# A change to a kernel

A Trainium2 kernel in raw Bass. Each change is traced through the code before it is run; then its result is given, and at the end why.

## The inputs

From the reference program:

~~~python
kernel_name = 'mk_adj_resnorm_d4_adj_r2_69b877'
~~~

The reference program's inputs, by name, type and shape:

~~~text
x: float32 [16, 512, 128]
adj: float32 [16, 512, 512]
L0_gnn_W: float32 [7, 144, 128]
L0_gnn_W_edges: float32 [7, 16]
L0_gnn_b: float32 [512, 128]
L1_gnn_bn1_gamma: float32 [128]
L1_gnn_bn1_beta: float32 [128]
L1_gnn_bn1_mean: float32 [128]
L1_gnn_bn1_var: float32 [128]
L1_gnn_w1: float32 [128, 128]
L1_gnn_b1: float32 [128]
L1_gnn_bn2_gamma: float32 [128]
L1_gnn_bn2_beta: float32 [128]
L1_gnn_bn2_mean: float32 [128]
L1_gnn_bn2_var: float32 [128]
L1_gnn_w2: float32 [128, 128]
L1_gnn_b2: float32 [128]
L1_gnn_w_skip: float32 [128, 128]
L1_gnn_b_skip: float32 [128]
L2_gnn_eps: float32 [1]
L2_gnn_W1: float32 [128, 256]
L2_gnn_b1: float32 [256]
L2_gnn_W2: float32 [256, 128]
L2_gnn_b2: float32 [128]
L3_gnn_w_se: float32 [3, 128]
L3_gnn_b_se: float32 [3]
L3_gnn_conv1_w: float32 [128, 128, 1]
L3_gnn_bn1_g: float32 [128]
L3_gnn_bn1_b: float32 [128]
L3_gnn_bn1_m: float32 [128]
L3_gnn_bn1_v: float32 [128]
L3_gnn_conv2_w: float32 [128, 128, 17]
L3_gnn_bn2_g: float32 [128]
L3_gnn_bn2_b: float32 [128]
L3_gnn_bn2_m: float32 [128]
L3_gnn_bn2_v: float32 [128]
L3_gnn_w_msg: float32 [128, 128]
L3_gnn_b_msg: float32 [128]
L3_gnn_w_ih: float32 [384, 256]
L3_gnn_b_ih: float32 [384]
L3_gnn_w_hh: float32 [384, 128]
L3_gnn_b_hh: float32 [384]
~~~

## The kernel

This version passes the check below. Parts that the changes do not touch are left out, as marked.

~~~python
from contextlib import ExitStack
import numpy as np
import concourse.bass as bass
from concourse import mybir
F32 = mybir.dt.float32
F16 = mybir.dt.float16
BF16 = mybir.dt.bfloat16
I32 = mybir.dt.int32
ALU = mybir.AluOpType
ACT = mybir.ActivationFunctionType
AX_X = mybir.AxisListType.X
P = 128
B, N, C = 16, 512, 128
T = N // P
NREL = 7
REL = 16
TAPS, PAD = 17, 8
HALF = N // 2
HPAD = HALF + PAD
SX = 16.0
SW = 256.0
SE = 1024.0
DOWN = 1.0 / SW
LRELU = 0.3
LN_EPS = 1e-5
RSQRT_SEED = 1597463007.0
HALF_SEED = RSQRT_SEED - 2 ** 22
QUAD, ROW_AT, COL_AT, ONE_AT = 32, 0, 16, 20
BLOCKS = [0, 1, 3, 4, 2, 5, 6]
WCOLS = {}
# ... lines 31 to 37 left out
NW = _at
NRAW = WCOLS["tap_sums"][0]
NFRONT = WCOLS["gcn2"][1]
BCOLS = {"gcn1": (0, 2 * C), "gcn2": (2 * C, 3 * C), "msg": (3 * C, 4 * C), "se": (4 * C, 4 * C + 4)}
NB = 4 * C + 4
VEC_VAR, VEC_GAMMA, VEC_BETA, VEC_MEAN, VEC_B1, VEC_EPS, VEC_IH, VEC_HH = 0, 4, 8, 12, 16, 18, 19, 22
NV = 25
MASK_ROW, LESS_ROW, MASK_COL, LESS_COL, MASK_ONE, LESS_ONE, LESS_BOTH, LESS_SECOND = range(8)
NM = 8
KD = 36
KD_RIGHT = 64
def row_masks():
    m = np.zeros((P, NM), np.float32)
    for t in range(T):
        for first, count, mask, less in ((ROW_AT, 4, MASK_ROW, LESS_ROW), (COL_AT, 4, MASK_COL, LESS_COL),
                                         (ONE_AT, 2, MASK_ONE, LESS_ONE)):
            for j in range(count):
                m[QUAD * t + first + j, mask] = SW
                m[QUAD * t + first + j, less] = -1.0 if j % 2 else 0.0
    m[:, LESS_BOTH] = m[:, LESS_ROW] + m[:, LESS_ONE]
    m[1, LESS_SECOND] = -1.0
    return m
def adj_resnorm(nc, x, xT, adj, adjT, weights, edge_w, edge_f, bias_rows, vecs, gin_b2, rel_b, ident, masks,
                bn_eps, out):
    ctx = ExitStack()
    with ctx:
        def sb(name, shape, dt=F32):
            return ctx.enter_context(nc.sbuf_tensor(name, shape, dt))
        def sem(name):
            return ctx.enter_context(nc.semaphore(name))
# ... lines 68 to 80 left out
        bn_shift = sb("bn_shift", [P, 4])
        bn_tmp = sb("bn_tmp", [P, 4])
# ... lines 83 to 90 left out
        ident_f = sb("ident_f", [P, P])
        ident_h = sb("ident_h", [P, P], F16)
        ident_b = sb("ident_b", [P, P], BF16)
        diagonal = sb("diagonal", [P, P])
# ... lines 95 to 143 left out
        x3T = sb("x3T", [P, N])
        x3T_hi, x3T_lo = sb("x3T_hi", [P, N], F16), sb("x3T_lo", [P, N], F16)
# ... lines 146 to 180 left out
        pa = ctx.enter_context(nc.psum_tensor("pa", [P, 4, N], F32))
        pb = ctx.enter_context(nc.psum_tensor("pb", [P, 2, N], F32))
        pc = ctx.enter_context(nc.psum_tensor("pc", [P, 2, N], F32))
        dist_bank = [pc[:, 0], pb[:, 0], pc[:, 0], pb[:, 0]]
        hidden_bank, input_bank, reset_bank, update_bank = pc[:, 1], pc[:, 0], pb[:, 0], pb[:, 1]
        def tiles(bank):
            return bank.rearrange("p (t c) -> p t c", t=T)
# ... lines 188 to 218 left out
        dve_step = sem("dve_step")
        pool_step = sem("pool_step")
        def W(name, lo=0, width=None):
            a, b = WCOLS[name]
            b = b if width is None else a + lo + width
            return w_hi[:, a + lo:b], w_lo[:, a + lo:b]
        class Counts:
            def __init__(self, eng, i):
# ... lines 227 to 239 left out
                self.prev_in, self.prev_a, self.prev_b, self.prev_c, self.prev_d = (at[k] for k in (1, 0, -1, -2, -3))
        def run(iteration, eng, prologue=None):
            if prologue is not None:
                prologue()
            for i in range(4):
                iteration(i)
            with eng.Fori(4, B - 1) as i:
                iteration(i)
            for i in range(B - 1, B + 3):
                iteration(i)
        block = ctx.enter_context(nc.Block())
        @block.sync
        def _(sp):
# ... lines 253 to 256 left out
            def prologue():
                sp.dma_start(at_in[:], adjT[0].rearrange("(t p) m -> p t m", p=P)).then_inc(s["at_loaded"], 16)
                sp.dma_start(x_in[:], x[0].rearrange("(t p) c -> p t c", p=P)).then_inc(s["x_loaded"], 16)
                sp.dma_start(xT_in[:], xT[0]).then_inc(s["x_loaded"], 16)
                sp.dma_start(a_in[:], adj[0].rearrange("(t p) m -> p t m", p=P)).then_inc(s["a_loaded"], 16)
                sp.dma_start(w_raw[:, 0:NFRONT], weights[:, 0:NFRONT]).then_inc(s["w_front_loaded"], 16)
                sp.dma_start(bias_sb, bias_rows).then_inc(s["biases_loaded"], 16)
                sp.dma_start(rel_b_sb[:], rel_b).then_inc(s["biases_loaded"], 16)
                sp.dma_start(gin_b2_sb[:], gin_b2).then_inc(s["biases_loaded"], 16)
                sp.dma_start(w_raw[:, NFRONT:], weights[:, NFRONT:]).then_inc(s["w_back_loaded"], 16)
            def iteration(i):
# ... lines 268 to 279 left out
                if c.has_b:
                    if c.again_b:
                        sp.wait_ge(kern_done[T - 1], c.prev_b)
                    else:
                        sp.wait_ge(s["ranks_done"], 3)
                    sp.dma_start(at_keep[:], adjT[i - 1].rearrange("(t p) m -> p t m", p=P))\
                        .then_inc(s["at_kept"], 16)
# ... lines 287 to 292 left out
        def _(pool):
# ... lines 294 to 303 left out
            pool.wait_ge(s["vecs_loaded"], 4 * 16)
            nc.gpsimd.tensor_copy(ident_h[:], ident_f[:]).then_inc(s["consts_set"], 1)
            nc.gpsimd.tensor_copy(ident_b[:], ident_f[:]).then_inc(s["consts_set"], 1)
            pool.wait_ge(s["biases_loaded"], 3 * 16)
            steps = [0]
            def step(ins):
                steps[0] += 1
                return ins.then_inc(pool_step, 1)
            def lo_part(dst, src, hi):
                return nc.gpsimd.tensor_tensor(dst, src, hi, ALU.subtract)
# ... lines 314 to 403 left out
            def prologue():
                pool.wait_ge(s["x_hi_done"], 1)
                nc.gpsimd.tensor_tensor(x_bias[:], x_in[:], rel_b_sb[:], ALU.add).then_inc(s["x_bias_done"], 1)
                a, b = WCOLS["conv2"]
                taps = w_raw[:, a + C:b].rearrange("p (j e c) -> p j e c", e=2, c=C)
                pool.wait_ge(s["w_back_loaded"], 16)
                pool.wait_ge(s["edge_psum"], NREL)
                nc.gpsimd.tensor_tensor(tap_sums.rearrange("p (j c) -> p j c", c=C), taps[:, :, 1], taps[:, :, 0],
                                        ALU.add).then_inc(s["tap_sums_done"], 1)
            run(iteration, pool, prologue)
        @block.scalar
        def _(act):
            def weights_hi_rest():
                act.wait_ge(s["w_back_loaded"], 16)
                nc.scalar.activation(w_hi[:, NFRONT:NRAW], w_raw[:, NFRONT:], ACT.Copy, scale=SW)
                act.wait_ge(s["tap_sums_done"], 1)
                nc.scalar.activation(w_hi[:, NRAW:], tap_sums, ACT.Copy, scale=SW).then_inc(s["w_hi_done"], 1)
            def hi_from(dst, src, scale=DOWN):
                return nc.scalar.activation(dst, src, ACT.Copy, scale=scale)
            def adjacency(src, hi, way, node_tiles):
                for t in node_tiles:
                    ins = nc.scalar.activation(hi[:, t], src[:, t], ACT.Copy, scale=SW,
                                               accum_out=sums[:, 2 * t + way:2 * t + way + 1])
                return ins
            def normalize(k, src, dst):
                for t in range(T):
                    ins = nc.scalar.activation(dst[:, t], src[:, t], ACT.Identity, scale=rstd[k][:, t:t + 1],
                                               bias=shift[k][:, t:t + 1])
                return ins
            def distance_exp(t, c):
                act.wait_ge(dist_psum[t], c.n_c)
                if t >= 2:
                    act.wait_ge(kern_done[t - 2], c.n_c)
                nc.scalar.activation(expd[:, t % 2], dist_bank[t], ACT.Exp, bias=feat[:, t, 3:4])\
                    .then_inc(exp_done[t], 1)
            def kernel_hi(t, c):
                act.wait_ge(kern_done[t], c.n_c)
                hi_from(kern_hi[:, t], kern[:, t], 1.0).then_inc(kern_hi_done[t], 1)
            def iteration(i):
                c = Counts(act, i)
                loaded = 16 * c.n_in if isinstance(i, int) else act.snap(i * 16 + 32)
                loaded_x = 32 * c.n_in if isinstance(i, int) else act.snap(i * 32 + 64)
                if c.has_a:
                    act.wait_ge(s["ax_psum"], c.n_a)
                    hi_from(ax_hi[:], pa[:, 0]).then_inc(s["ax_hi_done"], 1)
                if c.has_c:
                    act.wait_ge(s["x3T_psum"], c.n_c)
                    hi_from(x3T[:], pb[:, 0], 1.0).then_inc(s["x3T_done"], 1)
                    hi_from(x3T_hi[:], pb[:, 0], 1.0).then_inc(s["x3T_hi_done"], 1)
                if c.has_a:
                    act.wait_ge(s["atx_psum"], c.n_a)
                    hi_from(atx_hi[:], pa[:, 1]).then_inc(s["atx_hi_done"], 1)
                    act.wait_ge(s["sum_psum"], c.n_a)
                    hi_from(sum_rows[:], pa[:, 2].bitcast(F16)[:, 0:P], 1.0).then_inc(s["sum_rows_done"], 1)
                if c.has_c:
                    act.wait_ge(s["conv1_psum"], c.n_c)
                    nc.scalar.activation(h1[:, 0:2].rearrange("p e u -> p u e"),
                                         pc[:, 0].rearrange("p (u e) -> p u e", e=2), ACT.Relu,
                                         scale=conv1_scale[:], bias=conv1_shift[:]).then_inc(s["h1_done"], 1)
                if c.has_in:
                    act.wait_ge(s["sum_psum"], c.prev_in)
                    act.wait_ge(s["a_loaded"], loaded)
                    adjacency(a_in, a_hi, 0, range(0, 2))
                if c.has_b:
                    act.wait_ge(s["p2_psum"], c.n_b)
                    hi_from(p2_hi[:], pb[:, 0]).then_inc(s["p2_hi_done"], 1)
                    act.wait_ge(s["diag_sum_done"], c.n_b)
                    for k in range(2):
                        ins = hi_from(diag_hi[k], diag_sum[:, 2 * k:2 * k + 2], 1.0)
                    ins.then_inc(s["diag_hi_done"], 1)
                if c.has_c:
                    act.wait_ge(s["h1_sum_done"], c.n_c)
                    hi_from(h1_hi[:, :, PAD // 2:PAD // 2 + HALF], h1, 1.0).then_inc(s["h1_hi_done"], 1)
                if c.has_in:
                    adjacency(a_in, a_hi, 0, range(2, T)).then_inc(s["a_hi_done"], 1)
                if c.has_c:
                    act.wait_ge(s["featT_psum"], c.n_c)
                    hi_from(left_rows[:], pc[:, 0].bitcast(BF16)[0:KD, 0:N], 1.0).then_inc(s["left_done"], 1)
                if c.has_b:
                    act.wait_ge(s["gcn2_psum"], c.n_b)
                    nc.scalar.activation(relu_part[:], tiles(pb[:, 1]), ACT.Relu, scale=(1.0 - LRELU) * DOWN)\
                        .then_inc(s["relu2_done"], 1)
                if c.has_in:
                    act.wait_ge(s["x_loaded"], loaded_x)
                    hi_from(x_hi[:], x_in[:], SX).then_inc(s["x_hi_done"], 1)
                if c.has_c:
                    distance_exp(0, c)
# ... lines 491 to 494 left out
                if c.has_in:
                    act.wait_ge(rel_psum[T - 1], c.prev_in)
                    hi_from(xT_hi[:], xT_in[:], SX).then_inc(s["xT_hi_done"], 1)
                if c.has_c:
                    distance_exp(2, c)
# ... lines 500 to 503 left out
                if c.has_b:
                    act.wait_ge(norm_done[1], c.n_b)
                    normalize(1, y2, x2).then_inc(s["x2_done"], 1)
                    act.wait_ge(s["x2_done"], c.n_b)
                    hi_from(x2_hi[:], x2[:], 1.0).then_inc(s["x2_hi_done"], 1)
                if c.has_c:
                    kernel_hi(2, c)
                    act.wait_ge(s["msg_done"], c.n_c)
                    hi_from(msg_hi[:], msg, 1.0).then_inc(s["msg_hi_done"], 1)
                if c.has_a:
                    act.wait_ge(norm_done[0], c.n_a)
                    normalize(0, y1, x1).then_inc(s["x1_done"], 1)
                    act.wait_ge(s["x1_done"], c.n_a)
                    hi_from(x1_hi[:], x1[:], 1.0).then_inc(s["x1_hi_done"], 1)
                if c.has_c:
                    kernel_hi(3, c)
                    if c.again_c:
                        act.wait_ge(s["y4_done"], c.prev_c)
                    hi_from(x3_true[:], x3T[:], 1.0 / SX).then_inc(s["x3_true_done"], 1)
                if c.has_c:
                    act.wait_ge(s["conv_sum_done"], c.n_c)
                    nc.scalar.activation(xc.rearrange("p (u e) -> p e u", e=2), conv_sum, ACT.Relu,
                                         bias=conv2_shift[:]).then_inc(s["xc_done"], 1)
                    act.wait_ge(s["xc_done"], c.n_c)
                    hi_from(xc_hi[:], xc, 1.0).then_inc(s["xc_hi_done"], 1)
                if c.has_b:
                    act.wait_ge(s["agg_psum"], c.n_b)
                    hi_from(agg_hi[:], pb[:, 0]).then_inc(s["agg_hi_done"], 1)
                if c.has_a:
                    act.wait_ge(s["p1_psum"], c.n_a)
                    hi_from(p1_hi[:], pa[:, 2]).then_inc(s["p1_hi_done"], 1)
                if c.has_in:
                    act.wait_ge(s["bt_done"], c.prev_in)
# ... lines 537 to 557 left out
                if c.has_a:
                    act.wait_ge(s["g1_done"], c.n_a)
                    hi_from(g1_hi[:], g1, 1.0).then_inc(s["g1_hi_done"], 1)
                if c.has_c:
                    act.wait_ge(s["nmp_psum"], c.n_c)
                    hi_from(nmp_hi[:], pc[:, 0], 1.0 / SE).then_inc(s["nmp_hi_done"], 1)
                    act.wait_ge(s["hidden_psum"], c.n_c)
                    nc.scalar.activation(hidden_n[:], hidden_bank, ACT.Identity, bias=hidden_bias[:])\
# ... lines 566 to 585 left out
            def prologue():
                act.wait_ge(s["at_loaded"], 16)
                for k in range(2):
                    adjacency(at_in, at_hi, 1, range(2 * k, 2 * k + 2)).then_inc(at_hi_done[k], 1)
                act.wait_ge(s["x_loaded"], 2 * 16)
                hi_from(x_hi[:], x_in[:], SX).then_inc(s["x_hi_done"], 1)
                hi_from(xT_hi[:], xT_in[:], SX).then_inc(s["xT_hi_done"], 1)
                act.wait_ge(s["a_loaded"], 16)
                adjacency(a_in, a_hi, 0, range(T)).then_inc(s["a_hi_done"], 1)
                act.wait_ge(s["weights_folded"], 1)
                nc.scalar.activation(w_hi[:, 0:NFRONT], w_raw[:, 0:NFRONT], ACT.Copy, scale=SW)\
                    .then_inc(s["w_hi_done"], 1)
            run(iteration, act, prologue)
        @block.vector
        def _(dve):
            v = nc.vector
            steps = [0]
            def step(ins):
                steps[0] += 1
                ins.then_inc(dve_step, 1)
                return steps[0]
            def rsqrt(dst, src, tmp, gain):
                step(v.tensor_scalar(dst.bitcast(I32), src.bitcast(I32), -0.5, RSQRT_SEED, ALU.mult, ALU.add))
                for k in range(3):
                    dve.wait_ge(dve_step, steps[0])
                    step(v.scalar_tensor_tensor(out=tmp, in0=dst, scalar=-0.5, in1=dst, op0=ALU.mult, op1=ALU.mult))
                    dve.wait_ge(dve_step, steps[0])
                    step(v.tensor_tensor(tmp, tmp, src, ALU.mult))
                    dve.wait_ge(dve_step, steps[0])
                    step(v.scalar_tensor_tensor(out=dst, in0=tmp, scalar=1.5, in1=dst, op0=ALU.add, op1=ALU.mult))
                if gain != 1.0:
                    dve.wait_ge(dve_step, steps[0])
                    step(v.tensor_scalar(dst, dst, gain, None, ALU.mult))
# ... lines 619 to 641 left out
            step(v.tensor_scalar(gate_bias[:], gate_bias[:], 0.5, None, ALU.mult))
            step(v.tensor_scalar(hidden_bias[:], vec[:, VEC_HH + 2:VEC_HH + 3], SX * SW, None, ALU.mult))
            step(v.tensor_scalar(gin_b1[:], vec[:, VEC_B1:VEC_B1 + 2], SX, None, ALU.mult))
            v.tensor_copy(bn_tmp[:, 0:1], bn_shift[:, 0:1]).then_inc(s["vectors_done"], 1)
            dve.wait_ge(s["consts_set"], 8)
            def place(dst, cols, less, rows=P):
                step(v.scalar_tensor_tensor(out=dst, in0=rows_hi[0:rows, cols], scalar=mask_sb[0:rows, less:less + 1],
                                            in1=rows_f[0:rows, cols], op0=ALU.mult, op1=ALU.add))
            def round_rows(width):
                dve.wait_ge(dve_step, steps[0])
                step(v.tensor_copy(rows_hi[:, 0:width], rows_f[:, 0:width]))
                dve.wait_ge(dve_step, steps[0])
            def mask(k):
                return mask_sb[:, k:k + 1]
            def to_own_partitions(dst, width):
                dve.wait_ge(dve_step, steps[0])
                for t in range(T):
                    own = slice(QUAD * t, QUAD * (t + 1))
                    step(v.tensor_copy(dst[own, t], rank_all[own, 0:width]))
                dve.wait_ge(dve_step, steps[0])
            def relation_rows():
                dve.wait_ge(s["edge_psum"], NREL)
                step(v.tensor_scalar(rows_f[:, 0:2 * C], pc[:, 0, 0:2 * C], mask(MASK_ROW), None, ALU.mult))
                step(v.tensor_scalar(rows_f[:, 2 * C:4 * C], pc[:, 0, 2 * C:4 * C], mask(MASK_COL), None, ALU.mult))
                step(v.tensor_scalar(rows_f[:, 4 * C:NREL * C], pc[:, 1, 0:3 * C], mask(MASK_ONE), None, ALU.mult))
                round_rows(NREL * C)
            def prepare_weights():
                dve.wait_ge(s["rank_psum"], 1)
                a, b = WCOLS["gcn1"]
                step(v.tensor_scalar(w_raw[:, a:b], w_raw[:, a:b], bn_scale[:, 0:1], None, ALU.mult))
                a, b = WCOLS["gcn2"]
                v.tensor_scalar(w_raw[:, a:b], w_raw[:, a:b], bn_scale[:, 1:2], None, ALU.mult)\
                    .then_inc(s["weights_folded"], 1)
                place(rank_all[:, 0:2 * C], slice(0, 2 * C), LESS_ROW)
                place(rank_all[:, 2 * C:4 * C], slice(2 * C, 4 * C), LESS_COL)
                place(rank_all[:, 4 * C:], slice(4 * C, NREL * C), LESS_ONE)
                to_own_partitions(rank_rel, NREL * C)
                dve.wait_ge(s["w_hi_done"], 1)
                step(v.scalar_tensor_tensor(out=w_lo[:, 0:NFRONT], in0=w_raw[:, 0:NFRONT], scalar=SW,
                                            in1=w_hi[:, 0:NFRONT], op0=ALU.mult, op1=ALU.subtract))
                dve.wait_ge(s["biases_loaded"], 3 * 16)
                step(v.tensor_scalar(gin_b2_sb[:], gin_b2_sb[:], SX, None, ALU.mult))
                step(v.tensor_scalar(rows_b[:], bias_sb[:, 0:3 * C], mask(MASK_ONE), None, ALU.mult))
                dve.wait_ge(dve_step, steps[0])
                step(v.scalar_tensor_tensor(out=rows_f[:, 0:3 * C], in0=pb[:, 0, 0:3 * C], scalar=mask(MASK_ROW),
                                            in1=rows_b[:], op0=ALU.mult, op1=ALU.add))
                round_rows(3 * C)
                place(rank_all[:, 0:3 * C], slice(0, 3 * C), LESS_BOTH)
                to_own_partitions(rank_gcn, 3 * C)
                dve.wait_ge(dve_step, steps[0])
                v.tensor_copy(bn_tmp[:, 1:2], bn_shift[:, 0:1]).then_inc(s["ranks_done"], 1)
                step(v.tensor_scalar(bn_tmp[:, 3:4], vec[:, VEC_EPS:VEC_EPS + 1], SW, SW, ALU.mult, ALU.add))
                dve.wait_ge(dve_step, steps[0])
                v.tensor_scalar(diagonal[:], ident_f[:], bn_tmp[:, 3:4], None, ALU.mult).then_inc(s["ranks_done"], 1)
            def layer3_biases():
                step(v.tensor_scalar(rows_f[:, 0:C + 4], bias_sb[:, BCOLS["msg"][0]:BCOLS["se"][1]], SW, None, ALU.mult))
                round_rows(C + 4)
                place(rank_msg[:], slice(0, C + 4), LESS_SECOND, 2)
                dve.wait_ge(dve_step, steps[0])
                v.tensor_copy(bn_tmp[:, 2:3], bn_shift[:, 0:1]).then_inc(s["ranks_done"], 1)
            def weights_lo():
                dve.wait_ge(s["w_hi_done"], 2)
                step(v.scalar_tensor_tensor(out=w_lo[:, NFRONT:NRAW], in0=w_raw[:, NFRONT:], scalar=SW,
                                            in1=w_hi[:, NFRONT:NRAW], op0=ALU.mult, op1=ALU.subtract))
                step(v.scalar_tensor_tensor(out=w_lo[:, NRAW:], in0=tap_sums, scalar=SW, in1=w_hi[:, NRAW:],
                                            op0=ALU.mult, op1=ALU.subtract))
                dve.wait_ge(dve_step, steps[0])
                dve.wait_ge(s["consts_set"], 10)
                v.tensor_copy(bn_tmp[:, 0:1], bn_shift[:, 0:1]).then_inc(s["w_lo_done"], 1)
            def lo_from(dst, src, hi, scale=DOWN):
                return v.scalar_tensor_tensor(out=dst, in0=src, scalar=scale, in1=hi, op0=ALU.mult,
                                              op1=ALU.subtract)
            def norm_stats(k, src, src_scale):
                for t in range(T):
# ... lines 716 to 720 left out
                halved = step(v.tensor_scalar(half_var[k][:], mean_var[k][:, :, 1], LN_EPS * src_scale * src_scale,
                                              0.5, ALU.add, ALU.mult))
                step(v.tensor_scalar(minus_mean[k][:], mean_var[k][:, :, 0], -1.0, None, ALU.mult))
                dve.wait_ge(dve_step, halved)
                return v.tensor_scalar(rstd[k][:].bitcast(I32), half_var[k][:].bitcast(I32), -0.5, HALF_SEED,
                                       ALU.mult, ALU.add)
            def x_lo_part(n):
                dve.wait_ge(s["x_hi_done"], n)
                lo_from(x_lo[:], x_in[:], x_hi[:], SX).then_inc(s["x_lo_done"], 1)
            def xT_lo_part(n):
                dve.wait_ge(s["xT_hi_done"], n)
                lo_from(xT_lo[:], xT_in[:], xT_hi[:], SX).then_inc(s["xT_lo_done"], 1)
            def adjacency_lo(n):
                dve.wait_ge(s["a_hi_done"], n)
                lo_from(a_lo[:], a_in[:], a_hi[:], SW).then_inc(s["a_lo_done"], 1)
            def adjacencyT_lo(k, n):
                half = slice(2 * k, 2 * k + 2)
                dve.wait_ge(at_hi_done[k], n)
                ins = lo_from(at_lo[:, half], at_in[:, half], at_hi[:, half], SW)
                if k == 0:
                    step(ins)
                else:
                    ins.then_inc(s["at_lo_done"], 1)
# ... lines 744 to 746 left out
            def sums_hi():
                return step(v.tensor_scalar(sum_parts[:, :, 0], sums_twice, SX / SW, None, ALU.mult))
            def sums_lo():
                return v.scalar_tensor_tensor(out=sum_parts[:, :, 1], in0=sums_twice, scalar=SX / SW,
                                              in1=sum_parts[:, :, 0], op0=ALU.mult, op1=ALU.subtract)
            def prologue():
                adjacencyT_lo(0, 1)
# ... lines 754 to 765 left out
            def iteration(i):
                c = Counts(dve, i)
                kept = 16 * c.n_c if isinstance(i, int) else dve.snap(i * 16 - 16)
                def relation_max(t):
                    f = 2 if t % 2 == 0 else 0
                    seven = pa[:, f:f + 2].rearrange("p b n -> p (b n)")[:, 0:NREL * C]
                    dve.wait_ge(rel_psum[t], c.n_a)
                    v.tensor_reduce(rel_max[:, t], seven.rearrange("p (r c) -> p c r", r=NREL), AX_X, ALU.max)\
                        .then_inc(rel_read[t], 1)
                def kernel_tile(t):
                    dve.wait_ge(exp_done[t], c.n_c)
                    if t == 0:
                        dve.wait_ge(s["at_kept"], kept)
                    v.scalar_tensor_tensor(out=kern[:, t], in0=expd[:, t % 2], scalar=SE, in1=at_keep[:, t],
                                           op0=ALU.mult, op1=ALU.mult).then_inc(kern_done[t], 1)
                if c.has_a:
                    dve.wait_ge(s["ax_hi_done"], c.n_a)
                    lo_from(ax_lo[:], pa[:, 0], ax_hi[:]).then_inc(s["ax_lo_done"], 1)
                if c.has_c:
                    dve.wait_ge(s["x3T_hi_done"], c.n_c)
                    v.tensor_tensor(x3T_lo[:], x3T[:], x3T_hi[:], ALU.subtract).then_inc(s["x3T_lo_done"], 1)
                if c.has_c:
                    dve.wait_ge(s["feat_psum"], c.n_c)
                    pf = pb[:, 1, 0:4 * T].rearrange("p (t d) -> p t d", t=T)
                    v.tensor_scalar(feat[:, :, 0:3], pf[:, :, 0:3], 2.0 / (SX * SW), None, ALU.mult)\
                        .then_inc(s["feat_read"], 1)
                    dve.wait_ge(s["feat_read"], c.n_c)
                    step(v.scalar_tensor_tensor(out=feat_sq[:], in0=feat[:, :, 0:3], scalar=-0.25,
                                                in1=feat[:, :, 0:3], op0=ALU.mult, op1=ALU.mult))
                    dve.wait_ge(dve_step, steps[0])
                    step(v.tensor_reduce(feat[:, :, 3], feat_sq[:], AX_X, ALU.add))
                    dve.wait_ge(dve_step, steps[0])
                    step(v.tensor_copy(feat_parts[:, :, 0], feat[:]))
                    dve.wait_ge(dve_step, steps[0])
                    step(v.tensor_tensor(feat_rest[:], feat[:], feat_parts[:, :, 0], ALU.subtract))
                    dve.wait_ge(dve_step, steps[0])
                    step(v.tensor_copy(feat_parts[:, :, 1], feat_rest[:]))
                    dve.wait_ge(dve_step, steps[0])
                    step(v.tensor_tensor(feat_parts[:, :, 2], feat_rest[:], feat_parts[:, :, 1], ALU.subtract))
                    dve.wait_ge(dve_step, steps[0])
                    right = feat_cols[:, :, KD_RIGHT:KD_RIGHT + KD].rearrange("p t (a q) -> p t a q", a=3)
                    step(v.tensor_copy(right, feat_parts[:].rearrange("p t b d -> p t (b d)").unsqueeze(2)
                                       .to_broadcast([P, T, 3, 12])))
                    left = feat_cols[:, :, 0:KD].rearrange("p t (a b d) -> p t a b d", a=3, b=3)
                    for a in range(3):
                        ins = v.tensor_scalar(left[:, :, a, :, 0:3],
                                              feat_parts[:, :, a, 0:3].unsqueeze(2).to_broadcast([P, T, 3, 3]),
                                              0.5, None, ALU.mult)
                    ins.then_inc(s["feat_cols_done"], 1)
                if c.has_a:
                    dve.wait_ge(s["atx_hi_done"], c.n_a)
                    lo_from(atx_lo[:], pa[:, 1], atx_hi[:]).then_inc(s["atx_lo_done"], 1)
                if c.has_b:
                    dve.wait_ge(s["p2_hi_done"], c.n_b)
                    lo_from(p2_lo[:], pb[:, 0], p2_hi[:]).then_inc(s["p2_lo_done"], 1)
                if c.has_a:
                    relation_max(0)
                if c.has_c:
                    dve.wait_ge(s["featT_psum"], c.n_c)
                    v.tensor_copy(right_rows[:], pc[:, 0].bitcast(BF16)[KD_RIGHT:KD_RIGHT + KD, 0:N])\
                        .then_inc(s["right_done"], 1)
                if c.has_a:
                    relation_max(1)
                if c.has_b:
                    dve.wait_ge(s["relu2_done"], c.n_b)
                    v.scalar_tensor_tensor(out=gcn2_out[:], in0=tiles(pb[:, 1]), scalar=LRELU * DOWN,
                                           in1=relu_part[:], op0=ALU.mult, op1=ALU.add).then_inc(s["gcn2_done"], 1)
                if c.has_a:
# ... lines 834 to 843 left out
                if c.has_a:
                    dve.wait_ge(s["x_bias_done"], c.n_a)
                    dve.wait_ge(rel_read[T - 1], c.n_a)
                    v.scalar_tensor_tensor(out=y1[:], in0=rel_max[:], scalar=1.0 / (SX * SW), in1=x_bias[:],
                                           op0=ALU.mult, op1=ALU.add).then_inc(s["y1_done"], 1)
                    dve.wait_ge(s["y1_done"], c.n_a)
                    norm_stats(0, y1, 1.0).then_inc(seed_done[0], 1)
                if c.has_a and not c.again_a:
                    weights_lo()
                if c.has_c:
                    kernel_tile(2)
                    kernel_tile(3)
                if c.has_b:
                    dve.wait_ge(s["x2_hi_done"], c.n_b)
                    v.tensor_tensor(x2_lo[:], x2[:], x2_hi[:], ALU.subtract).then_inc(s["x2_lo_done"], 1)
                if c.has_c:
                    even_psum, sum_psum, odd_psum = pc[:, 1, 0:HALF], pc[:, 1, HALF:N], pa[:, 3]
                    x3_parity = x3T[:].rearrange("p (u e) -> p e u", e=2)
                    dve.wait_ge(s["conv2_psum"], c.n_c)
                    even_first = step(v.scalar_tensor_tensor(out=conv_sum[:, 0], in0=even_psum, scalar=conv2_scale[:],
                                                             in1=x3_parity[:, 0], op0=ALU.mult, op1=ALU.add))
                    step(v.scalar_tensor_tensor(out=conv_sum[:, 1], in0=sum_psum, scalar=conv2_scale[:],
                                                in1=x3_parity[:, 1], op0=ALU.mult, op1=ALU.add))
                    dve.wait_ge(dve_step, steps[0])
                    step(v.scalar_tensor_tensor(out=conv_sum[:, 1], in0=even_psum, scalar=conv2_minus[:],
                                                in1=conv_sum[:, 1], op0=ALU.mult, op1=ALU.add))
                if c.has_in and c.has_c:
                    x_lo_part(c.n_in)
                    xT_lo_part(c.n_in)
                if c.has_c:
                    dve.wait_ge(s["conv2_odd_psum"], c.n_c)
                    dve.wait_ge(dve_step, even_first)
# ... lines 876 to 881 left out
                if c.has_a:
                    dve.wait_ge(s["x1_hi_done"], c.n_a)
                    v.tensor_tensor(x1_lo[:], x1[:], x1_hi[:], ALU.subtract).then_inc(s["x1_lo_done"], 1)
                if c.has_in:
                    if not c.has_c:
                        x_lo_part(c.n_in)
                        xT_lo_part(c.n_in)
                    adjacency_lo(c.n_in)
                if c.has_b:
                    dve.wait_ge(s["agg_hi_done"], c.n_b)
                    lo_from(agg_lo[:], pb[:, 0], agg_hi[:]).then_inc(s["agg_lo_done"], 1)
                if c.has_a:
                    if not c.again_a:
                        layer3_biases()
                    if c.again_a:
                        dve.wait_ge(s["agg_psum"], c.prev_a)
                    step(v.tensor_copy(bt_hi[:], at_hi[:]))
# ... lines 899 to 976 left out
        def _(pe):
            def product(dst, left, right, start, stop, skip=False):
                (lh, ll), (rh, rl) = left, right
                nc.tensor.matmul(dst, lh, rh, start=start, stop=False, skip_group_check=skip)
                nc.tensor.matmul(dst, lh, rl, start=False, stop=False, skip_group_check=skip)
                return nc.tensor.matmul(dst, ll, rh, start=False, stop=stop, skip_group_check=skip)
            def over_nodes(dst, left, right):
                for t in range(T):
                    last = product(dst, (left[0][:, t], left[1][:, t]), (right[0][:, t], right[1][:, t]),
                                   start=(t == 0), stop=t == T - 1)
                return last
            def nodes(pair, t):
                return pair[0][:, t * P:(t + 1) * P], pair[1][:, t * P:(t + 1) * P]
            A, AT, BT = (a_hi, a_lo), (at_hi, at_lo), (bt_hi, bt_lo)
# ... lines 991 to 995 left out
            def shift_products():
                pe.wait_ge(s["vectors_done"], 1)
                pe.wait_ge(s["w_front_loaded"], 16)
                a, b = WCOLS["gcn1"]
                nc.tensor.matmul(pb[:, 0, 0:2 * C], shift_bc[:, 0], w_raw[:, a:b], start=True, stop=True)
                a, b = WCOLS["gcn2"]
                nc.tensor.matmul(pb[:, 0, 2 * C:3 * C], shift_bc[:, 1], w_raw[:, a:b], start=True, stop=True)\
                    .then_inc(s["rank_psum"], 1)
            def iteration(i):
                c = Counts(pe, i)
                def adjacency_x():
                    pe.wait_ge(s["at_lo_done"], c.n_a)
                    pe.wait_ge(s["x_lo_done"], c.n_a)
                    if c.again_a:
                        pe.wait_ge(s["gcn1_free"], c.prev_a)
                    over_nodes(pa[:, 0], (x_hi, x_lo), AT).then_inc(s["ax_psum"], 1)
                    if not c.again_a:
                        shift_products()
                def adjacencyT_x():
                    pe.wait_ge(s["a_lo_done"], c.n_a)
                    over_nodes(pa[:, 1], (x_hi, x_lo), A).then_inc(s["atx_psum"], 1)
                    pe.wait_ge(s["consts_set"], 10)
                    pe.wait_ge(s["sum_cols_done"], c.n_a)
                    nc.tensor.transpose(pa[:, 2].bitcast(F16)[:, 0:P], sum_cols[:], ident_h[:])\
                        .then_inc(s["sum_psum"], 1)
                def relations(t):
# ... lines 1022 to 1030 left out
                    if t >= 2:
                        pe.wait_ge(rel_read[t - 2], c.n_a)
                    if t == 0 and not c.again_a:
                        pe.wait_ge(s["w_hi_done"], 1)
                        pe.wait_ge(s["ranks_done"], 1)
                    nc.tensor.matmul(pa[:, f], sum_rows[:], rank_rel[:, t, 0:4 * C], start=True, stop=False)
                    product(pa[:, f, 0:2 * C], nodes((ax_hi, ax_lo), t), W("rel", 0, 2 * C), False, False)
                    product(pa[:, f, 2 * C:4 * C], nodes((atx_hi, atx_lo), t), W("rel", 2 * C, 2 * C), False, True)
                    nc.tensor.matmul(pa[:, f + 1, 0:3 * C], sum_rows[:], rank_rel[:, t, 4 * C:], start=True,
                                     stop=False)
                    product(pa[:, f + 1, 0:3 * C], nodes((xT_hi, xT_lo), t), W("rel", 4 * C, 3 * C), False, True)\
                        .then_inc(rel_psum[t], 1)
                def gcn_p1():
                    pe.wait_ge(s["x1_lo_done"], c.n_a)
                    over_nodes(pa[:, 2], (x1_hi, x1_lo), AT).then_inc(s["p1_psum"], 1)
                def gcn_first():
                    pe.wait_ge(s["p1_lo_done"], c.n_a)
                    for t in range(T):
                        dst = pa[:, t // 2, (t % 2) * 2 * C:(t % 2 + 1) * 2 * C]
                        nc.tensor.matmul(dst, sum_rows[:], rank_gcn[:, t, 0:2 * C], start=True, stop=False)
                        last = product(dst, nodes((p1_hi, p1_lo), t), W("gcn1"), False, True)
                        if t % 2:
                            last.then_inc(gcn1_psum[t // 2], 1)
                def gcn_p2():
                    pe.wait_ge(s["g1_lo_done"], c.n_b)
                    if not c.again_b:
                        pe.wait_ge(s["ranks_done"], 3)
                        pe.wait_ge(s["w_lo_done"], 1)
                    pe.wait_ge(s["bt_done"], c.n_b)
                    if c.has_c:
                        pe.wait_ge(s["x3T_hi_done"], c.n_c)
                    over_nodes(pb[:, 0], (g1_hi, g1_lo), BT).then_inc(s["p2_psum"], 1)
                def gcn_second():
                    pe.wait_ge(s["p2_lo_done"], c.n_b)
                    if c.has_c:
                        pe.wait_ge(s["feat_read"], c.n_c)
                    for t in range(T):
                        dst = tiles(pb[:, 1])[:, t]
                        nc.tensor.matmul(dst, sum_rows_b[:], rank_gcn[:, t, 2 * C:], start=True, stop=False)
                        last = product(dst, nodes((p2_hi, p2_lo), t), W("gcn2"), False, True)
                    last.then_inc(s["gcn2_psum"], 1)
                def gin_aggregate():
                    pe.wait_ge(s["x2_lo_done"], c.n_b)
                    if c.has_c:
                        pe.wait_ge(exp_done[T - 1], c.n_c)
                    pe.wait_ge(s["diag_done"], c.n_b)
                    over_nodes(pb[:, 0], (x2_hi, x2_lo), BT).then_inc(s["agg_psum"], 1)
                def gin_hidden():
                    pe.wait_ge(s["agg_lo_done"], c.n_b)
                    for k in range(2):
                        product(pb[:, 1 - k], W("gin1", k * C, C), (agg_hi[:], agg_lo[:]), True, True)\
                            .then_inc(hid_psum[k], 1)
                def gin_out():
                    pe.wait_ge(s["hid_lo_done"], c.n_b)
                    for t in range(T):
                        dst = tiles(pb[:, 1])[:, t]
                        product(dst, nodes((hid_hi[:, 0], hid_lo[:, 0]), t), W("gin2", 0, C), True, False)
                        last = product(dst, nodes((hid_hi[:, 1], hid_lo[:, 1]), t), W("gin2", C, C), False, True)
                    last.then_inc(s["gin_psum"], 1)
                def transpose_x3():
                    pe.wait_ge(s["x3_done"], c.n_c)
                    if c.again_c:
                        pe.wait_ge(s["reset_done"], c.prev_c)
                    for t in range(T):
                        last = nc.tensor.transpose(pb[:, 0, t * P:(t + 1) * P], x3[:, t], ident_f[:])
                    last.then_inc(s["x3T_psum"], 1)
                def conv1():
                    pe.wait_ge(s["x3T_lo_done"], c.n_c)
                    if c.again_c:
                        pe.wait_ge(s["n_pre_done"], c.prev_c)
                    product(pc[:, 0], W("conv1"), (x3T_hi[:], x3T_lo[:]), True, True).then_inc(s["conv1_psum"], 1)
                def features():
                    if c.again_c:
                        pe.wait_ge(s["update_done"], c.prev_c)
                    for t in range(T):
                        dst = pb[:, 1, 4 * t:4 * t + 4]
                        nc.tensor.matmul(dst, ones2[:], rank_msg[:, C:C + 4], start=True, stop=False)
                        last = product(dst, nodes((x3T_hi, x3T_lo), t), W("se"), False, True)
                    last.then_inc(s["feat_psum"], 1)
                def feature_rows():
                    pe.wait_ge(s["feat_cols_done"], c.n_c)
                    pe.wait_ge(s["h1_done"], c.n_c)
                    for t in range(T):
                        last = nc.tensor.transpose(pc[:, 0].bitcast(BF16)[:, t * P:(t + 1) * P], feat_cols[:, t],
                                                   ident_b[:])
                    last.then_inc(s["featT_psum"], 1)
                def distances(t):
                    if t == 0:
                        pe.wait_ge(s["left_done"], c.n_c)
                        pe.wait_ge(s["right_done"], c.n_c)
                    if t == 1 and c.has_b:
                        pe.wait_ge(s["p2_lo_done"], c.n_b)
                    if t >= 2:
                        pe.wait_ge(exp_done[t - 2], c.n_c)
                    nc.tensor.matmul(dist_bank[t], left_rows[:, t * P:(t + 1) * P], right_rows[:], start=True,
                                     stop=True).then_inc(dist_psum[t], 1)
                def messages():
                    pe.wait_ge(exp_done[2], c.n_c)
                    for t in range(T):
                        dst = tiles(pc[:, 0])[:, t]
                        nc.tensor.matmul(dst, ones2[:], rank_msg[:, 0:C], start=True, stop=False)
                        last = product(dst, nodes((x3T_hi, x3T_lo), t), W("msg"), False, True)
                    last.then_inc(s["msg_psum"], 1)
                def conv2_even(taps):
                    if taps[0] == 0:
                        pe.wait_ge(s["h1_lo_done"], c.n_c)
                    for j in taps:
                        product(pc[:, 1, 0:HALF], W("conv2", 2 * j * C, C),
                                (h1_hi[:, 0, j:j + HALF], h1_lo[:, 0, j:j + HALF]), j == 0, j == TAPS // 2)
                def conv2_sum(taps):
                    for j in taps:
                        weights_j = W("tap_sums", (j - 1) * C, C) if j else W("conv2", 0, C)
                        last = product(pc[:, 1, HALF:N], weights_j, (h1_hi[:, 2, j:j + HALF], h1_lo[:, 2, j:j + HALF]),
                                       j == 0, j == TAPS // 2)
                    if taps[-1] == TAPS // 2:
                        last.then_inc(s["conv2_psum"], 1)
                def conv2_odd(taps):
                    if taps[0] == 1 and c.has_a:
                        pe.wait_ge(rel_read[2], c.n_a)
                    for j in taps:
                        last = product(pa[:, 3, 0:HALF + 1], W("conv2", (2 * j - 1) * C, C),
                                       (h1_hi[:, 1, j - 1:j + HALF], h1_lo[:, 1, j - 1:j + HALF]),
                                       j == 1, j == TAPS // 2)
                    if taps[-1] == TAPS // 2:
                        last.then_inc(s["conv2_odd_psum"], 1)
                def nmp():
                    pe.wait_ge(s["msg_lo_done"], c.n_c)
                    pe.wait_ge(s["kern_lo_done"], c.n_c)
                    over_nodes(pc[:, 0], (msg_hi, msg_lo), (kern_hi, kern_lo)).then_inc(s["nmp_psum"], 1)
                x3_pair, xc_pair, nmp_pair = (x3T_hi[:], x3T_lo[:]), (xc_hi[:], xc_lo[:]), (nmp_hi[:], nmp_lo[:])
                def gru_hidden():
                    pe.wait_ge(s["conv_sum_done"], c.n_c)
                    product(hidden_bank, W("hh", 2 * C, C), x3_pair, True, True).then_inc(s["hidden_psum"], 1)
# ... lines 1164 to 1178 left out
                def transpose_y4():
                    pe.wait_ge(s["y4_done"], c.n_d)
                    if c.has_c:
                        pe.wait_ge(s["conv_sum_done"], c.n_c)
                    if c.again_d:
                        pe.wait_ge(s["result_done"], c.prev_d)
                    for t in range(T):
                        last = nc.tensor.transpose(pa[:, 3, t * P:(t + 1) * P], y4[:, t * P:(t + 1) * P], ident_f[:])
                    last.then_inc(s["y4T_psum"], 1)
# ... lines 1188 to 1200 left out
def kernel(**inputs):
# ... lines 1202 to 1240 left out
    for name, value in arrays.items():
        feeds[f"in_{name}_dram"] = value
        args.append(nc.dram_tensor(f"in_{name}_dram", value.shape, _mybir.dt.from_np(value.dtype),
                                   kind="ExternalInput").ap())
    args.append(nc.dram_tensor("out_dram", (B, N, C), _mybir.dt.float32, kind="ExternalOutput").ap())
# ... lines 1246 to 1249 left out
~~~

## The check

Each version is built for the chip and then run in the instruction-level simulator with its race detector on. The run must end, and the outputs must be finite and agree with the reference within bounds. A version can fail by a data race, a semaphore race, a deadlock, NaN or inf, wrong values, a read of memory that it has not written, or a refusal by the build. The simulator fills memory that was never written with NaN and refuses most reads of bytes that still belong to an earlier tile.

## Change 1, to the kernel above

~~~diff
--- before.py
+++ after.py
@@ -448,8 +448,8 @@
                     hi_from(ax_hi[:], pa[:, 0]).then_inc(s["ax_hi_done"], 1)
                 if c.has_c:
                     act.wait_ge(s["x3T_psum"], c.n_c)
+                    hi_from(x3T_hi[:], pb[:, 0], 1.0).then_inc(s["x3T_hi_done"], 1)
                     hi_from(x3T[:], pb[:, 0], 1.0).then_inc(s["x3T_done"], 1)
-                    hi_from(x3T_hi[:], pb[:, 0], 1.0).then_inc(s["x3T_hi_done"], 1)
                 if c.has_a:
                     act.wait_ge(s["atx_psum"], c.n_a)
                     hi_from(atx_hi[:], pa[:, 1]).then_inc(s["atx_hi_done"], 1)
@@ -679,6 +679,9 @@
                 dve.wait_ge(s["w_hi_done"], 1)
                 step(v.scalar_tensor_tensor(out=w_lo[:, 0:NFRONT], in0=w_raw[:, 0:NFRONT], scalar=SW,
                                             in1=w_hi[:, 0:NFRONT], op0=ALU.mult, op1=ALU.subtract))
+                dve.wait_ge(dve_step, steps[0])
+                v.tensor_copy(bn_tmp[:, 1:2], bn_shift[:, 0:1]).then_inc(s["ranks_done"], 1)
+            def gcn_rows():
                 dve.wait_ge(s["biases_loaded"], 3 * 16)
                 step(v.tensor_scalar(gin_b2_sb[:], gin_b2_sb[:], SX, None, ALU.mult))
                 step(v.tensor_scalar(rows_b[:], bias_sb[:, 0:3 * C], mask(MASK_ONE), None, ALU.mult))
@@ -688,11 +691,11 @@
                 round_rows(3 * C)
                 place(rank_all[:, 0:3 * C], slice(0, 3 * C), LESS_BOTH)
                 to_own_partitions(rank_gcn, 3 * C)
-                dve.wait_ge(dve_step, steps[0])
-                v.tensor_copy(bn_tmp[:, 1:2], bn_shift[:, 0:1]).then_inc(s["ranks_done"], 1)
                 step(v.tensor_scalar(bn_tmp[:, 3:4], vec[:, VEC_EPS:VEC_EPS + 1], SW, SW, ALU.mult, ALU.add))
                 dve.wait_ge(dve_step, steps[0])
-                v.tensor_scalar(diagonal[:], ident_f[:], bn_tmp[:, 3:4], None, ALU.mult).then_inc(s["ranks_done"], 1)
+                step(v.tensor_scalar(diagonal[:], ident_f[:], bn_tmp[:, 3:4], None, ALU.mult))
+                dve.wait_ge(dve_step, steps[0])
+                v.tensor_copy(bn_tmp[:, 0:1], bn_shift[:, 0:1]).then_inc(s["ranks_done"], 1)
             def layer3_biases():
                 step(v.tensor_scalar(rows_f[:, 0:C + 4], bias_sb[:, BCOLS["msg"][0]:BCOLS["se"][1]], SW, None, ALU.mult))
                 round_rows(C + 4)
@@ -783,7 +786,7 @@
                     lo_from(ax_lo[:], pa[:, 0], ax_hi[:]).then_inc(s["ax_lo_done"], 1)
                 if c.has_c:
                     dve.wait_ge(s["x3T_hi_done"], c.n_c)
-                    v.tensor_tensor(x3T_lo[:], x3T[:], x3T_hi[:], ALU.subtract).then_inc(s["x3T_lo_done"], 1)
+                    v.tensor_tensor(x3T_lo[:], pb[:, 0], x3T_hi[:], ALU.subtract).then_inc(s["x3T_lo_done"], 1)
                 if c.has_c:
                     dve.wait_ge(s["feat_psum"], c.n_c)
                     pf = pb[:, 1, 0:4 * T].rearrange("p (t d) -> p t d", t=T)
@@ -815,6 +818,8 @@
                 if c.has_a:
                     dve.wait_ge(s["atx_hi_done"], c.n_a)
                     lo_from(atx_lo[:], pa[:, 1], atx_hi[:]).then_inc(s["atx_lo_done"], 1)
+                    if not c.again_a:
+                        gcn_rows()
                 if c.has_b:
                     dve.wait_ge(s["p2_hi_done"], c.n_b)
                     lo_from(p2_lo[:], pb[:, 0], p2_hi[:]).then_inc(s["p2_lo_done"], 1)
@@ -1045,6 +1050,8 @@
                     over_nodes(pa[:, 2], (x1_hi, x1_lo), AT).then_inc(s["p1_psum"], 1)
                 def gcn_first():
                     pe.wait_ge(s["p1_lo_done"], c.n_a)
+                    if not c.again_a:
+                        pe.wait_ge(s["ranks_done"], 2)
                     for t in range(T):
                         dst = pa[:, t // 2, (t % 2) * 2 * C:(t % 2 + 1) * 2 * C]
                         nc.tensor.matmul(dst, sum_rows[:], rank_gcn[:, t, 0:2 * C], start=True, stop=False)
@@ -1058,7 +1065,8 @@
                         pe.wait_ge(s["w_lo_done"], 1)
                     pe.wait_ge(s["bt_done"], c.n_b)
                     if c.has_c:
-                        pe.wait_ge(s["x3T_hi_done"], c.n_c)
+                        pe.wait_ge(s["x3T_done"], c.n_c)
+                        pe.wait_ge(s["x3T_lo_done"], c.n_c)
                     over_nodes(pb[:, 0], (g1_hi, g1_lo), BT).then_inc(s["p2_psum"], 1)
                 def gcn_second():
                     pe.wait_ge(s["p2_lo_done"], c.n_b)
~~~

### Trace

1. The diff by hunk.
 - ACT, stage c: the copies from `pb[:, 0]` swap, so `x3T_hi` (F16) comes first and `x3T` (F32) second.
 - `prepare_weights`: `ranks_done` now rises after the front `w_lo`. The bias part becomes `gcn_rows`.
 - The end of `gcn_rows`: `diagonal` becomes a `step`, then a copy into `bn_tmp[:, 0:1]` raises `ranks_done`.
 - DVE, stage c: `x3T_lo` reads `pb[:, 0]` in place of `x3T`.
 - DVE, stage a, first trip: `gcn_rows()` after `atx_lo`.
 - PE `gcn_first`: first trip waits `ranks_done` 2.
 - PE `gcn_p2`: waits `x3T_done` and `x3T_lo_done` in place of `x3T_hi_done`.

2. The count of `ranks_done`. Before, `prepare_weights` gave 1 and 2, and `layer3_biases` gave 3. Now `prepare_weights` gives 1, `gcn_rows` gives 2 and `layer3_biases` gives 3. All come from DVE in queue order. `relations` waits for 1 and needs `rank_rel` and the front `w_lo`. `to_own_partitions(rank_rel, NREL * C)` ends in a `dve_step` wait, and the `w_lo` step is followed by the new `dve.wait_ge(dve_step, steps[0])`. That wait is sufficient.

3. Does `rank_gcn` reach its readers? `gcn_first` reads columns `0:2 * C` after the new wait for 2. That increment stands after `to_own_partitions(rank_gcn, 3 * C)` and after the wait on `diagonal`. `gcn_second` follows `gcn_p2`, which waits for 3 on its first trip. Later graphs reuse constant data. A hidden reader of `diagonal` with a wait for 2 would still be served; its line is left out.

4. Does `gcn_rows` still find the shift products in `pb[:, 0, 0:3 * C]`? They are written by `shift_products` on PE and `rank_psum` is awaited earlier by DVE in `prepare_weights`. The next printed PE writer of that bank is `gcn_p2` for the first graph, one iteration later, which waits `ranks_done` 3. `transpose_x3` comes later still through `x3_done`. The source survives.

5. Scratch buffers. `rows_f`, `rows_hi` and `rank_all` were last read by the relation part, whose `to_own_partitions` ended with a completion wait. Inside `gcn_rows`, `rows_b` is awaited before use, `round_rows` waits on both sides, and `to_own_partitions` waits before reading `rank_all`. `bn_tmp[:, 3:4]` is awaited before it serves as a scalar. The copy to `bn_tmp[:, 0:1]` is followed by `weights_lo` writing the same dummy column; both are on the DVE queue, with completion waits of later steps between them. No conflict is found here.

6. Can the move hang? First trip: DVE does `ax_lo`, `atx_lo`, `gcn_rows`, then `relation_max(0)`. `gcn_rows` waits only on `biases_loaded` at 48, raised by three prologue DMAs, and on its own steps. PE needs `atx_lo` and `ranks_done` 1 for `relations`, both earlier. `gcn_first` needs 2, well before `p1_lo` is done on DVE. No cycle appears. The scaling of `gin_b2_sb` moves later; its consumers lie in left-out lines, so nothing is claimed of them.

7. `gcn_p2` with stage c present. `x3T_done` and `x3T_lo_done` both count once per c graph, and both waits use `c.n_c`. For the first c graph, i = 2, both reach 1. A middle trip such as i = 8 gives 7, and the last c trip, i = 17, gives 16 under the same indexing. The DVE producer of `x3T_lo` stands before `p2_lo` in the DVE body and needs only `ax_lo` and `x3T_hi`. No reversed dependency follows from the printed lines. PE therefore overwrites `pb[:, 0]` only after both readers end. `distances(1)`, which also writes that bank, is behind `left_done` and `right_done`, raised later on the same ACT and DVE queues.

8. Are later readers of `x3T` safe now that `x3T_hi_done` no longer covers it? The DVE read through `x3_parity` waits `conv2_psum`. That needs `conv2_even`, hence `h1_lo_done`, and so the ACT `h1` work that follows `x3T` on ACT's FIFO. ACT's own `x3_true` read follows `kernel_hi(3, c)`, whose `kern_done[3]` depends on a later ACT exp. Both printed readers close.

9. Operand legality: `v.tensor_tensor(x3T_lo[:], pb[:, 0], x3T_hi[:], ALU.subtract)` has one PSUM input and one SBUF input, and writes F16 to SBUF. VectorE may take one PSUM tensor. The values are the same, since `x3T` was a scale 1.0 F32 copy of that bank.

10. What orders the new DVE read of `pb[:, 0]` against ACT? PE is finished, by `x3T_psum`. ACT issues `x3T_hi`, raising `x3T_hi_done`, and then `hi_from(x3T[:], pb[:, 0], 1.0)`, raising `x3T_done`. DVE waits only `dve.wait_ge(s["x3T_hi_done"], c.n_c)`. At i = 2 the value 1 releases DVE just as ACT starts its second pass over 512 columns. Both engines then read all 128 partitions of one 2 KiB bank. No DVE wait on `x3T_done` stands between.

11. Is read against read harmless? The values are unchanged by reading, so an address view finds no hazard. The Trainium skill's PSUM page says otherwise: ScalarE and VectorE on the same bank and quadrant at once raise `PSUM_COLLISION`, reads against reads included, and colliding reads return wrong data. The printed pair that reads one bank in parallel, `left_rows` and `right_rows` on `pc[:, 0]`, uses partitions 0 to 35 and 64 to 99, which are disjoint quadrants. Here every quadrant is shared.

12. Does another line separate them? If DVE were late with `ax_lo`, the ACT pass could be over first, but `ax_hi` precedes `x3T_hi` on ACT and nothing forces that delay. The new `x3T_done` wait sits on PE and guards only the overwrite. The conflict stays open on every c trip.

13. Weighing: the moved bias work, counts and overwrites close. The one open place is the unordered ACT and DVE access to bank `pb[:, 0]`, possible from i = 2 on. The forecast is a PSUM bank conflict, with doubt remaining whether the detector counts two reads.

Verdict before the run: it fails with a data race (chance of passing: 42 in 100).

### Result

The version failed with a data race.

~~~text
PsumBankConflict: PSUM bank conflict (core 0): DVE READ(pb) and the earlier Activation READ(pb) both use PSUM bank 4, partitions 0-31, and nothing orders them: the earlier instruction is Activation instruction #78 and engine DVE is only synchronized with Activation instructions through #77.
Prior Instruction I-1081 : ACT Activation out=[dt.float32@x3T_set:[[512, 128], [1, 512]]] in=[dt.float32@pb_set:[[1024, 128], [1, 512]], 0, 1, 0] func=ActivationFunctionType.Copy  update:S[x3T_done]++1
Current Instruction I-1985 : DVE TensorTensor wait:S[x3T_hi_done]>=1 out=[dt.float16@x3T_lo_set:[[512, 128], [1, 512]]] in=[dt.float32@pb_set:[[1024, 128], [1, 512]], dt.float16@x3T_hi_set:[[512, 128], [1, 512]]] op=AluOpType.subtract  update:S[x3T_lo_done]++1
~~~

## Trying a fix

Step 10 found this fault. ACT I-1081, Activation #78, reads `pb[:, 0]` (bank 4) and raises `x3T_done`; DVE I-1985 waits only `x3T_hi_done`>=1, covering #77. The repair tried here places the DVE read after #78, so DVE itself needs an `x3T_done` wait.

~~~diff
--- before.py
+++ after.py
@@ -787,4 +787,5 @@
                 if c.has_c:
                     dve.wait_ge(s["x3T_hi_done"], c.n_c)
+                    dve.wait_ge(s["x3T_done"], c.n_c)
                     v.tensor_tensor(x3T_lo[:], pb[:, 0], x3T_hi[:], ALU.subtract).then_inc(s["x3T_lo_done"], 1)
                 if c.has_c:
~~~

Both ACT passes over `pb[:, 0]` end before DVE starts, and `gcn_p2` still waits for `x3T_lo_done` before it overwrites the bank. `x3T_done` rises once per c trip, so `c.n_c` is the right count, and ACT needs nothing from DVE between its two copies, so no cycle arises. The remaining risk is a second fault in the moved bias rows, whose `gin_b2_sb` consumers are left out. Chance of passing: 87 in 100.

The patched version passed the check.

The run confirms that the added DVE wait on `x3T_done` orders its read of `pb[:, 0]` behind both ACT copies, which cures the fault; the patched version was not run on a chip. The try's claim that DVE itself needs an `x3T_done` wait is too strong: with the two ACT copies back in their old order, the `x3T_hi_done` wait would cover both reads. The patch gives up the early start of `x3T_lo` after the first ACT copy. The older `x3T_hi_done` wait on DVE and the `x3T_done` wait in `gcn_p2` are now implied by others. The moved bias rows passed along with it, not tested alone.

## Why change 1 failed

The deciding rule is on the Trainium skill's PSUM page: two engines may not use one bank and quadrant at once, reads against reads included. That page reports the error and wrong read data as measured on trn2, so overlapping reads could give both on a chip (this kernel was not run there). Before the change DVE read the SBUF copy `x3T`, and `x3T_hi_done` was raised by the later ACT copy, so both ACT reads came first.

The trace in hindsight. Step 10 decided it, and step 11 rightly supplied the rule for two reads. The result settles the doubt in step 13: the checker does count a read against a read.

Step 7's count of 16 at i = 17 rests on the partly left-out `Counts`, and no `gcn_p2` is due there, since stage b holds graph i - 1 and B is 16. Step 8 passes through the producer of `h1_lo_done`, which is left out. In the patched version DVE's earlier wait on `x3T_done` covers the `x3_parity` read directly; the failing run does not test whether that was needed. The bias move of steps 2 to 6 stands unchanged in the patched version.

To carry over. When a change lets one engine read a PSUM bank and quadrant that another engine also uses, or reorders the accesses that its wait covers, check that a wait orders every such pair, in either direction: two reads also conflict.
